# A change to a kernel

A Trainium2 kernel in Tile for eight cores. Each change is traced through the code before it is run; then its result is given, and at the end why.

## The inputs

From the reference program:

~~~python
kernel_name = 'mk_audio_tower_d1_tok_audfeat2048_r4_40c506'
~~~

The reference program's inputs, by name, type and shape, before any split over the cores:

~~~text
x: bfloat16 [64, 4096, 1]
L0_tok_W: bfloat16 [512, 128]
L0_tok_b: bfloat16 [512]
L0_attn_Wq: bfloat16 [3, 512, 512]
L0_attn_Wk: bfloat16 [3, 512, 512]
L0_attn_Wv: bfloat16 [3, 512, 512]
L0_attn_fc_w: bfloat16 [512, 512]
L0_attn_fc_b: bfloat16 [512]
L0_ffn_gate_w: bfloat16 [512, 8]
L0_ffn_w1: bfloat16 [8, 512, 448]
L0_ffn_w2: bfloat16 [8, 448, 512]
L0_ffn_w3: bfloat16 [8, 512, 448]
L0_ffn_sw1: bfloat16 [512, 448]
L0_ffn_sw2: bfloat16 [448, 512]
L0_ffn_sw3: bfloat16 [512, 448]
L0_ffn_expert_bias: bfloat16 [8]
~~~

## The kernel

This version passes the check below. Parts that the changes do not touch are left out, as marked.

~~~python
from contextlib import ExitStack
import ml_dtypes
import numpy as np
from concourse import bass, mybir
from concourse.libnrt import get_dma_mask_from_physical
from concourse.libnrt import ArmIdentity
F32 = mybir.dt.float32
BF = mybir.dt.bfloat16
F16 = mybir.dt.float16
AF = mybir.ActivationFunctionType
ALU = mybir.AluOpType
AX = mybir.AxisListType
I32 = mybir.dt.int32
D = 512
NB = 8
NT = 63
T = NB * NT
TP = 2 * NT
NJ = T // TP
PIECES = [
    (0, 0, D // 2), (0, D // 2, D), (1, 0, D // 2), (1, D // 2, D),
    (2, 0, D // 2), (2, D // 2, D), (3, D // 2, D), (3, 0, D // 2),
]
H = 3
E = 8
HID = 448
EPS = 1e-5
DENSE = 2
SLOTS = {2: (0, 128, 0, 0), 3: (128, 128, 1, 0), 4: (256, 96, 2, 0), 5: (352, 64, 3, 0), 6: (416, 64, 3, 64)}
NS = 480
ROWS = (128, 128, 96, 128)
def input_shard_spec():
    return {"x": (("core_a", "core_b", "hbm"), None, None)}
def _consts():
    n = 128
    ident = np.eye(n)
    tri = np.triu(np.ones((n, n)), 1)
    ones = np.ones((n, n))
    ca = np.concatenate([ident, tri, ones], axis=1).astype(np.float16)
    iota = np.broadcast_to(np.arange(n)[None, :], (n, n)).astype(np.float16)
    owner = np.zeros((4, n))
    slot = np.zeros((n, 4))
    caps = np.where(np.arange(E) < DENSE, 1e9, 0.0)
    for p, (_, w, g, q) in SLOTS.items():
        owner[g, q : q + w] = p
        slot[q : q + w, g] = np.arange(w)
        caps[p] = w
    rows = np.concatenate([np.repeat(np.arange(DENSE)[:, None], n, 1), owner]).reshape(1, -1)
    rowsel = np.zeros((E, E, n))
# ... lines 50 to 59 left out
def _ranks():
    by_rank = {}
    for k in range(512):
        a = ArmIdentity(k, n=512)
        by_rank[a.node_id_4, a.logical] = a.pa
    return by_rank
def kernel(tc, ins, outs):
# ... lines 67 to 70 left out
    names = ("ca", "iota", "rowsel", "cf", "blocks")
    cnp = dict(zip(names, _consts()))
    cdr = {k: nc.inline_tensor(a, name=k + "_d") for k, a in cnp.items()}
    groups = [list(range(8))]
    by_rank = _ranks()
    outf = out[:, :, :].rearrange("(r a) n f -> r (a n) f", r=8)
    with (
# ... lines 78 to 80 left out
        tc.sbuf_pool(name="sm", bufs=4) as sm,
        tc.psum_pool(name="acc", bufs=1) as pacc,
        tc.psum_pool(name="pw", bufs=4) as pw,
        ExitStack() as es,
    ):
        def psum(shape, dt=F32):
            return pw.tile(shape, dt, name="pw", tag="w")
        dts = {"ca": F16, "iota": F16, "rowsel": F16, "cf": F32}
        cs = {k: cp.tile(list(cnp[k].shape), dts[k], name=k) for k in dts}
        ident = cs["ca"][:, 0:128]
# ... lines 91 to 96 left out
        identb = cp.tile([128, 128], BF, name="identb")
        onesb = cp.tile([1, 128], BF, name="onesb")
        blocks = cp.tile([128, TP], BF, name="blocks")
        mhalf = cp.tile([128, 1], F32, name="mhalf")
        v.memset(mhalf[:], -0.5)
        gw = cp.tile([128, 4, E], BF, name="gw")
        ebias = cp.tile([128, E], BF, name="ebias")
        acc = [pacc.tile([128, D], F32, name=f"acc{j}") for j in range(NJ)]
        x2 = ap_.tile([TP, NJ, D], F16, name="x2")
        hS = ap_.tile([128, 4, T], BF, name="hS")
        x2T = ap_.tile([128, 4, T], F16, name="x2T")
        def acc_add(j, lhsT, rhs, cols=slice(0, D), to=None, start=False):
            nc.tensor.matmul(
                (acc[j] if to is None else to)[0 : lhsT.shape[-1], cols], lhsT, rhs,
                start=start, stop=True, skip_group_check=True,
            )
        def stats(js, neg):
            n = len(js)
            st = sm.tile([TP, n, 6], F32, name="bst", tag="bst")
            mv = sm.tile([TP, n, 2], F32, name="bmv", tag="bmv")
            rs = sm.tile([TP, n, 1], F32, name="brs", tag="brs")
            for i, j in enumerate(js):
                v.bn_stats(st[:, i, :], acc[j][0:TP, :])
            for i in range(n):
                v.bn_aggr(mv[:, i, :], st[:, i, :])
            v.tensor_scalar(mv[:, :, 1:2], mv[:, :, 1:2], EPS, None, op0=ALU.add)
            half = mhalf[0:TP, :].unsqueeze(1).to_broadcast([TP, n, 1])
            nc.gpsimd.tensor_tensor(rs[:], mv[:, :, 1:2], half, op=ALU.pow)
            res = []
            for i, j in enumerate(js):
                nm = None
                if j in neg:
                    nm = sm.tile([TP, 1], F32, name="bnm", tag="bnm")
                    nc.gpsimd.tensor_scalar(
                        nm[:], mv[:, i, 0:1], rs[:, i, :], -1.0, op0=ALU.mult, op1=ALU.mult
                    )
                res.append((mv[:, i, :], rs[:, i, :], nm))
            return res
        def normalize(dst, j, mv, rs, nm):
            if nm is None:
                v.tensor_scalar(
                    dst[0:TP, j, :], acc[j][0:TP, :], mv[:, 0:1], rs,
                    op0=ALU.subtract, op1=ALU.mult,
                )
            else:
                nc.scalar.activation(
                    dst[0:TP, j, :], acc[j][0:TP, :], AF.Identity, bias=nm[:], scale=rs
                )
        guA = wp.tile([128, E, 4, 2 * HID], BF, name="guA")
        gu_s = wp.tile([128, 4, 2 * HID], BF, name="gu_s")
        dn_s = wp.tile([128, 4, D], BF, name="dn_s")
        def load_gate_up(gu, w1, w3):
            return [
                nc.sync.dma_start(out=gu[:, :, 0:HID], in_=w1),
                nc.sync.dma_start(out=gu[:, :, HID:512], in_=w3[:, :, 384:448]),
                nc.sync.dma_start(out=gu[:, :, 512:896], in_=w3[:, :, 0:384]),
            ]
        def load_expert(gu, dn, w1, w3, w2):
            return load_gate_up(gu, w1, w3) + [
                nc.sync.dma_start(out=dn[:, 0:3, :], in_=w2[0]),
                nc.sync.dma_start(out=dn[0:64, 3, :], in_=w2[1]),
            ]
        def behind(ins, dmas):
            for d in dmas:
                tc.add_manual_dep(
                    d.ins, ins.ins.name,
                    mybir.DependencyInfo(mybir.DependencyClass.Sync, mybir.DependencyReason.DATA),
                    reason="loads behind the exchanges",
                )
        def expert_src(e):
            if isinstance(e, int) and e < 0:
                w1, w3, w2 = (ins[f"L0_ffn_sw{k}"][:, :].unsqueeze(0) for k in (1, 3, 2))
            else:
                w1, w3, w2 = (ins[f"L0_ffn_w{k}"][bass.ds(e, 1)] for k in (1, 3, 2))
            up = [w.rearrange("o (p c) n -> p (o c) n", c=4) for w in (w1, w3)]
            return (
                *up,
                (
                    w2[:, 0:384, :].rearrange("o (c p) n -> p (o c) n", p=128),
                    w2[:, 384:448, :].rearrange("o p n -> p (o n)"),
                ),
            )
        with tc.sbuf_pool(name="att", bufs=2, side="right") as at:
            bias = at.tile([1, 2, D], BF, name="bias", bufs=1)
            early = ExitStack()
            ea = early.enter_context(tc.sbuf_pool(name="early", bufs=1))
            gm0 = at.tile([128, 8, 1, 2, 128], F16, name="gm0", bufs=1)
            gm = at.tile([128, 8, 2, 2, 128], F16, name="gm", bufs=1)
            gg = at.tile([128, 8, 3, 2, 128], F16, name="gg", bufs=1)
            gm0send = ea.tile([128, 1, 2, 128], F16, name="gm0send", bufs=1)
            gmsend = ea.tile([128, 2, 2, 128], F16, name="gmsend", bufs=1)
            ggsend = ea.tile([128, 3, 2, 128], F16, name="ggsend", bufs=1)
            patchT = ea.tile([128, T + 2], BF, name="patchT", bufs=1)
            tokwT = ea.tile([128, D], BF, name="tokwT", bufs=1)
            xn = ea.tile([TP, NJ, D], F16, name="xn", bufs=1)
            xnT = at.tile([128, 4, T], F16, name="xnT", bufs=1)
            rr = "(p c) e -> p c e"
            with tc.collective(replica_groups=groups, shared_outs=[gm0[:], gm[:], gg[:]], sems=3) as cc:
                xseg = ea.tile([128, NJ, 128], BF, name="xseg", bufs=1)
                tokw = ea.tile([128, 4, 128], BF, name="tokw", bufs=1)
                xa = x[:, :, :]
                v.memset(xseg[96:128, NJ - 1, :], 0)
                nc.sync.dma_start(
                    out=xseg[:, 0:3, :],
                    in_=bass.AP(xa.tensor, 0, [[64, 128], [64 * 128, 3], [1, 128]]),
# ... lines 202 to 205 left out
                )
                nc.sync.dma_start(
                    out=tokw[:], in_=ins["L0_tok_W"][:, :].rearrange("(c p) k -> p c k", p=128)
                )
                nc.scalar.dma_start(out=cs["ca"][:], in_=cdr["ca"][:, :])
                nc.scalar.dma_start(out=bias[:, 0, :], in_=ins["L0_tok_b"][:].unsqueeze(0))
                nc.scalar.dma_start(out=bias[:, 1, :], in_=ins["L0_attn_fc_b"][:].unsqueeze(0))
                pid = nc.sync.partition_id()
                pa = nc.sync.snap((pid // 4) * 256)
                pb = nc.sync.snap((pid % 4) * 128)
                wqs = [ea.tile([128, 4, 256], BF, name=f"wqs{h}", bufs=1) for h in range(3)]
                wvs = [ea.tile([128, 4, 256], BF, name=f"wvs{h}", bufs=1) for h in range(3)]
                wks = [ea.tile([128, 4, 128], BF, name=f"wks{h}", bufs=1) for h in range(3)]
                fcs = ea.tile([128, D], BF, name="fcs", bufs=1)
                for h in range(3):
                    nc.sync.dma_start(
                        out=wqs[h][:],
                        in_=ins["L0_attn_Wq"][h].rearrange(rr, c=4)[:, :, bass.ds(pa, 256)],
                    )
                    nc.sync.dma_start(
                        out=wks[h][:],
                        in_=ins["L0_attn_Wk"][h].rearrange(rr, c=4)[:, :, bass.ds(pb, 128)],
                    )
                nc.sync.dma_start(out=fcs[:], in_=ins["L0_attn_fc_w"][bass.ds(pb, 128), :])
                for h in range(3):
                    nc.sync.dma_start(
                        out=wvs[h][:],
                        in_=ins["L0_attn_Wv"][h].rearrange(rr, c=4)[:, :, bass.ds(pa, 256)],
                    )
                idle = ea.tile([128, D], BF, name="idle", bufs=1)
                v.memset(idle[:], 0)
                pidle = psum([128, D])
                def warm(n):
                    nc.tensor.matmul(pidle[:, 0:n], idle[:, 0:128], idle[:, 0:n], start=True, stop=True)
# ... lines 240 to 244 left out
                def part_mm(lw, rw):
                    p = psum([128, 2, 128])
                    for i in range(2):
                        for dc in range(4):
                            nc.tensor.matmul(
                                p[:, i, :], lw[:, dc, i * 128 : (i + 1) * 128], rw[:, dc, :],
                                start=dc == 0, stop=dc == 3,
                            )
                    return p
                def part(dst, lw, rw, scale=1.0):
                    return nc.scalar.mul(dst, part_mm(lw, rw)[:], scale)
                def gather(k, dst, src):
                    return cc.remote_dma_broadcast_einops(
                        dst[:].rearrange("p r a b c -> p r (a b c)"),
                        src[:].rearrange("p a b c -> p (a b c)"),
                        remote_sem=cc.sems[k], repeat="R p f -> S p R f",
                    )
                def token(j):
                    nc.tensor.matmul(
                        acc[j][:], patchT[:, j * TP : j * TP + 128], tokwT[:], start=False, stop=True
                    )
                def token_bias(j):
                    nc.tensor.matmul(acc[j][:], onesb[:], bias[:, 0, :], start=True, stop=False)
                def turn_xn(j):
                    p = psum([128, 4, TP], F16)
                    for c in range(4):
                        nc.tensor.transpose(
                            p[:, c, :], xn[:, j, c * 128 : (c + 1) * 128], ident[0:TP, 0:TP]
                        )
                    (v.tensor_copy if j % 2 else nc.scalar.copy)(
                        xnT[:, :, j * TP : (j + 1) * TP], p[:]
                    )
                ET = mybir.EngineType
                with tc.manual_schedule(engines={ET.PE, ET.DVE, ET.Activation, ET.Pool}):
                    pt = psum([128, NJ, 128], BF)
                    for j in range(NJ):
                        nc.tensor.transpose(pt[:, j, :], xseg[:, j, :], identb[:])
# ... lines 282 to 307 left out
                    fcT = ea.tile([128, 4, 128], BF, name="fcT", bufs=1)
# ... lines 309 to 327 left out
                def Mw(h, ec, c):
                    g, i = (gm, h - 1) if h else (gm0, 0)
                    return g[:, (ec // 2) * 4 + c, i, ec % 2, :]
                def Gw(h, ec):
                    a = (ec // 2) * 4
                    return gg[:, a : a + 4, h, ec % 2, :]
                def scores(h):
                    QT = at.tile([128, 4, T], F16, name="QT")
# ... lines 336 to 351 left out
                    s = at.tile([TP, NJ, TP], F32, name="sm")
# ... lines 353 to 356 left out
                    nmx = sm.tile([TP, NJ], F32, name="nmx", tag="nmx")
                    den = sm.tile([TP, NJ], F32, name="den", tag="den")
                    v.tensor_reduce(nmx[:], s[:], axis=AX.X, op=ALU.max, negate=True)
                    w = at.tile([TP, NJ, TP], F16, name="w")
# ... lines 361 to 365 left out
                    rec = sm.tile([TP, NJ], F32, name="rec", tag="rec")
                    v.reciprocal(rec[:], den[:])
                    return w, rec
                def values(heads, done=None, before=None, mid=None, after=None):
                    V = {h: at.tile([TP, NJ, D], F16, name="V") for h, _ in heads}
                    steps = [(j, h, wr) for j in range(NJ) for h, wr in heads]
                    def add(i):
                        j, h, (w, _) = steps[i]
                        acc_add(j, w[:, j, :], V[h][:, j, :])
                        if done and h == heads[-1][0]:
                            done(j)
# ... lines 377 to 412 left out
            dnA = wd.tile([128, E, 4, D], BF, name="dnA")
# ... lines 414 to 418 left out
            def turn(j):
                p = psum([128, 4, TP], F16)
                for c in range(4):
                    nc.tensor.transpose(p[:, c, :], x2[:, j, c::4], ident[0:TP, 0:TP])
                return (v.tensor_copy if j == 3 else nc.scalar.copy)(
                    x2T[:, :, j * TP : (j + 1) * TP], p[:]
                )
            lgs = []
            def gate(j):
                if not lgs:
                    bank = psum([128, 2, 2 * TP])
                    lgs.append(bank[0:TP, 1, 0 : NJ * E].rearrange("p (j e) -> p j e", j=NJ))
                    lgs.append(bank[:, 0, :])
                lg = lgs[0]
                for c in range(4):
                    nc.tensor.matmul(
                        lg[:, j, :], x2T[:, c, j * TP : (j + 1) * TP], gw[:, c, :],
                        start=c == 0, stop=c == 3,
                    )
            order = es.enter_context(ExitStack())
            def fix_order(i):
                if i == 4:
                    order.enter_context(
                        tc.manual_schedule(engines={ET.PE, ET.DVE, ET.Activation, ET.Pool})
                    )
            last = []
            def done(j):
                st = stats([j], ())[0]
                if j < NJ - 1:
                    normalize(x2, j, *st)
                else:
                    last.append(st)
            values(
                [(1, wr1), (2, wr2)], done, fix_order,
                mid=lambda i: i == 7 and turn(0),
                after=lambda i: i == 7 and (turn(1), gate(0)),
            )
        with (
            tc.sbuf_pool(name="ffn", bufs=2, side="right", reuse_waits="tile") as fp,
        ):
            def hidden(i, gu, xin, dst, lo=0, hi=T, exp_table=False, later=None, between=None, bank=None,
                       at=None):
                w = hi - lo
                two = psum([128, 2, w]) if 2 * w <= 512 and i < 3 else None
                def chunk(m):
                    if bank is not None:
                        p = bank
                    else:
                        p = psum([128, w]) if two is None else two[:, m // 4, :]
                    for c in range(4):
                        nc.tensor.matmul(
                            p[:, 0:w], gu(c, m), xin[:, c, lo:hi], start=c == 0, stop=c == 3
                        )
                    return p
                n = 64 if i == 3 else 128
                g = chunk(i)
                if between:
                    between()
                u = g[64:128, :] if i == 3 else chunk(4 + i)[:, 0:w]
                if exp_table:
                    th = fp.tile([128, hi - lo], F32, name="th", tag="th", bufs=3)
                    gg = fp.tile([128, T], BF, name="sg", tag="sg", bufs=3)[:, 0 : hi - lo]
                    act = lambda: nc.scalar.activation(th[0:n, :], g[0:n, :], AF.Tanh, scale=0.5)
                    if later is None:
                        act()
                    else:
                        later.append(act)
                    steps = [
                        lambda: v.scalar_tensor_tensor(
                            gg[0:n, :], th[0:n, :], 1.0, g[0:n, :], op0=ALU.add, op1=ALU.mult
                        ),
                        lambda: v.scalar_tensor_tensor(
                            dst[0:n, i, lo:hi], gg[0:n, :], 0.5, u, op0=ALU.mult, op1=ALU.mult
                        ),
                    ]
                    if later is None:
                        for f in steps:
                            f()
                    else:
                        later.extend(steps)
                    return
                sg = fp.tile([128, T], BF, name="sg", tag="sg", bufs=3)
                nc.scalar.activation(sg[0:n, lo:hi], g[0:n, :], AF.Silu)
                if at is not None:
                    v.tensor_tensor(dst[at : at + n, lo:hi], u, sg[0:n, lo:hi], op=ALU.mult)
                elif later is None:
                    v.tensor_tensor(dst[0:n, i, lo:hi], u, sg[0:n, lo:hi], op=ALU.mult)
                else:
                    later.append(
                        lambda: v.tensor_tensor(
                            dst[0:n, i, lo:hi], u, sg[0:n, lo:hi], op=ALU.mult
                        )
                    )
            def rows_down(j, h, dn, cols=slice(0, D), to=None, ks=range(4)):
                for k in ks:
                    n = 64 if k == 3 else 128
                    acc_add(
                        j, h[0:n, k, j * TP : (j + 1) * TP], dn(n, k, cols), cols, to,
                        to is not None and k == 0,
                    )
            def shared_hidden(i, lo, hi, **how):
                hidden(i, lambda c, m: gu_s[:, c, m * 128 : (m + 1) * 128], x2T, hS, lo, hi, **how)
            def shared_down(j, ks=range(4)):
                rows_down(j, hS, lambda n, k, cols: dn_s[0:n, k, cols], ks=ks)
            R = [TP, NJ, E]
            def rt(nm, shape=R, dt=F32):
                return sm.tile(shape, dt, name=nm, tag=nm, bufs=1)
# ... lines 526 to 528 left out
            def first_half(i, **how):
                shared_hidden(i, 0, 2 * TP, exp_table=True, **how)
# ... lines 531 to 542 left out
            def bc(a):
                return a.unsqueeze(2).to_broadcast(R)
# ... lines 545 to 556 left out
            post[1]()
            v.tensor_tensor(sc[:], ex[:], bc(rec[:]), op=ALU.mult)
            post[2]()
            v.tensor_tensor(tt[:], sc[:], ebias[0:TP].unsqueeze(1).to_broadcast(R), op=ALU.add)
            post[4]()
            ix = rt("ix", R, mybir.dt.uint32)
# ... lines 563 to 571 left out
            for k in range(2):
                v.tensor_tensor(
                    sels[k][:], eidx.unsqueeze(1).to_broadcast(R), bc(ixf[:, :, k]), op=ALU.is_equal
                )
            selb = rt("selb", R, F16)
            v.tensor_tensor(selb[:], sels[0][:], sels[1][:], op=ALU.add)
            scm16 = rt("scm16", R, F16)
            v.tensor_tensor(scm16[:], sc[:], selb[:], op=ALU.mult)
            post[8]()
            scm = rt("scm")
            nc.gpsimd.tensor_tensor(scm[:], sc[:], selb[:], op=ALU.mult)
            shared_hidden(1, 2 * TP, T)
            shared_down(0, (0, 1))
# ... lines 585 to 587 left out
            shared_down(0, (3, 2))
            ct = psum([TP, E])
            for j in range(NJ):
                nc.tensor.matmul(
                    ct[:], ones[0:TP, 0:TP], selb[:, j, :], start=j == 0, stop=j == NJ - 1
                )
            RS = [TP, E, E]
# ... lines 595 to 597 left out
            oh = rt("oh", RS)
            v.scalar_tensor_tensor(key[:], ct[:], 8.0, desc8, op0=ALU.mult, op1=ALU.add)
            v.tensor_tensor(
                gt[:], key[:].unsqueeze(1).to_broadcast(RS), key[:].unsqueeze(2).to_broadcast(RS),
                op=ALU.is_gt,
            )
            v.tensor_reduce(pos[:], gt[:], axis=AX.X, op=ALU.add)
            cts = rt("cts", [TP, 1, E])
            v.tensor_copy(cts[:, 0, :], ct[:])
            posd = rt("posd", [E, E])
            posc = rt("posc", [E, 1])
            v.scalar_tensor_tensor(
                posd[:], pos[0:E, :], 1.0, ident[0:E, 0:E], op0=ALU.mult, op1=ALU.mult,
                accum_out=posc[:],
            )
            own = rt("own", [E, (DENSE + 4) * 128], F16)
            def owners(lo, hi):
                lo, hi = lo * 128, hi * 128
                v.tensor_scalar(own[:, lo:hi], owner[:, lo:hi], posc[:], None, op0=ALU.is_equal)
            owners(0, DENSE)
            def rank_rows(src):
                prT = psum([E, NJ, TP], F16)
                for j in range(NJ):
                    nc.tensor.transpose(prT[:, j, :], src[:, j, :], ident[0:TP, 0:TP])
                rT = fp.tile([E, T], F16, name="rT", tag="rT")
                nc.scalar.copy(rT[:], prT[:].rearrange("e j n -> e (j n)"))
                return rT
            def row(k, rT, sel=None):
                p = psum([128, T])
                lhsT = own[:, k * 128 : (k + 1) * 128] if sel is None else sel
                nc.tensor.matmul(p[:], lhsT, rT[:], start=True, stop=True)
                return p
# ... lines 630 to 636 left out
            def by_size(nm, src, n, eng):
                tmp = rt(nm + "t", [TP, n, E, E])
                o = rt(nm, [TP, n, E])
                for a in range(n):
                    eng.tensor_tensor(
                        tmp[:, a], src[:, a, :].unsqueeze(1).to_broadcast(RS), oh[:], op=ALU.mult
                    )
                def finish():
                    v.tensor_reduce(o[:], tmp[:], axis=AX.X, op=ALU.add)
                    return o
                return finish() if eng is v else finish
            idxp = by_size("idxp", eidx.unsqueeze(1), 1, v)
            idxi = rt("idxi", [1, E], I32)
            v.tensor_copy(idxi[:], idxp[0:1, 0, :])
            for f in late_mult:
                f()
            dn2 = fp.tile([128, D], BF, name="dnp", bufs=1)
            h2 = fp.tile([128, T], BF, name="hpair", bufs=1)
            for p in range(DENSE):
                e = nc.sync.value_load(idxi[0:1, p : p + 1], min_val=0, max_val=E - 1)
                nc.sync.dma_start(out=dn2[p * 64 : p * 64 + 64, :], in_=expert_src(e)[2][1])
            class Dense:
                def __init__(self, p, srow, tag="hD", bufs=2):
                    self.p = p
                    self.pair = isinstance(p, int)
                    sb = fp.tile([128, T], F16, name="sb", tag="sb")
                    nc.scalar.copy(sb[:], srow[:])
                    self.xs = fp.tile([128, 4, T], F16, name="xs", tag="xs")
                    for c in range(4):
                        v.tensor_tensor(self.xs[:, c, :], x2T[:, c, :], sb[:], op=ALU.mult)
                    n = 3 if self.pair else 4
                    self.h = fp.tile([128, n, T], BF, name=tag, tag=tag, bufs=bufs)
                def expert(self):
                    p = self.p
                    at = bass.ds(p, 1) if isinstance(p, int) else p
                    self.e = nc.tensor.value_load(idxi[0:1, at], min_val=0, max_val=E - 1)
                    return self
                def hidden(self, i, hi=T):
                    def gu(c, m):
                        w = guA[:, bass.ds(self.e, 1), c, m * 128 : (m + 1) * 128]
                        return w.rearrange("p o n -> p (o n)")
                    if i == 3 and self.pair:
                        hidden(i, gu, self.xs, h2, hi=hi, at=self.p * 64)
                    else:
                        hidden(i, gu, self.xs, self.h, hi=hi)
                def down(self, j, cols=slice(0, D), to=None):
                    def dn(n, k, cols):
                        return dnA[0:n, bass.ds(self.e, 1), k, cols].rearrange("p o n -> p (o n)")
                    rows_down(j, self.h, dn, cols, to, range(3) if self.pair else range(4))
                    if self.pair and self.p:
                        acc_add(j, h2[:, j * TP : (j + 1) * TP], dn2[:, cols], cols, to)
            d0 = Dense(0, row(0, scT))
            r1 = row(1, scT)
            shared_down(2)
            rk = psum([TP, NJ, E])
            nc.tensor.matmul(
                rk[:].rearrange("p j e -> p (j e)"), tri[0:TP, 0:TP],
                selb[:].rearrange("p j e -> p (j e)"), start=True, stop=False,
            )
            for j in range(NJ - 1):
                n = NJ - 1 - j
                nc.tensor.matmul(
                    rk[:, j + 1 :, :], ones[0:TP, 0:TP],
                    selb[:, j, :].unsqueeze(1).to_broadcast([TP, n, E]),
                    start=False, stop=(j == NJ - 2),
                )
            rm = rt("rm")
            rm16 = rt("rm16", R, F16)
            v.scalar_tensor_tensor(rm[:], rk[:], 1.0, selb[:], op0=ALU.add, op1=ALU.mult)
            v.tensor_scalar(rm[:], rm[:], -1.0, None, op0=ALU.add)
            v.tensor_copy(rm16[:], rm[:])
            shared_down(3)
            d0.expert()
            wx = [
                (fp.tile([128, 4, 2 * HID], BF, name=f"gu{i}", bufs=1),
                 fp.tile([128, 4, D], BF, name=f"dn{i}", bufs=1))
                for i in range(3)
            ] + [(gu_s, dn_s)]
            own_w = {}
            def reload(i):
                p = list(SLOTS)[i]
                e = nc.sync.value_load(idxi[0:1, p : p + 1], min_val=0, max_val=E - 1)
                own_w[p] = wx[i]
                load_expert(*own_w[p], *expert_src(e))
            for i in range(4):
                reload(i)
            scB = by_size("scB", scm, NJ, nc.gpsimd)
            rmB = by_size("rmB", rm, NJ, nc.gpsimd)
            d0.hidden(0)
            d1 = Dense(1, r1)
            owners(DENSE, DENSE + 4)
            rT = rank_rows(rm16)
            d0.hidden(1)
            scB, rmB = scB(), rmB()
            d0.hidden(2)
            PT = []
            def combiner(g):
                r = fp.tile([128, T], F16, name="sb", tag="sb")
                nc.scalar.copy(r[:], row(DENSE + g, rT)[:])
                PT.append(fp.tile([128, T], BF, name=f"PT{g}", tag=f"PT{g}", bufs=1))
                v.tensor_scalar(PT[g][:], r[:], c32[:, g : g + 1], None, op0=ALU.is_equal)
            PA = fp.tile([TP, NJ, NS], F16, name="PA", bufs=1)
            def dispatcher(j, eng):
                for p, (s0, w, _, _) in SLOTS.items():
                    eng.tensor_scalar(
                        PA[:, j, s0 : s0 + w], iota[0:TP, 0:w], rmB[:, j, p : p + 1],
                        scB[:, j, p : p + 1], op0=ALU.is_equal, op1=ALU.mult,
                    )
            dispatcher(2, nc.gpsimd)
            dispatcher(3, nc.gpsimd)
            d0.hidden(3)
            dispatcher(0, v)
            d1.expert()
            last_tile = (NJ - 1) * TP
            d1.hidden(0, last_tile)
            combiner(0)
            dispatcher(1, v)
            d1.hidden(1, last_tile)
            combiner(1)
            cp_ = by_size("cp", cts, 1, v)
            over = rt("over", [1, E])
            overm = rt("overm", [1, 1])
            overi = rt("overi", [1, E + 3], I32)
            overp = rt("overp", [1, 2, E])
            overl = rt("overl", [1, 2])
            v.tensor_tensor(over[:], cp_[0:1, 0, :], caps[0:1], op=ALU.subtract)
            v.tensor_reduce(overm[:], over[:], axis=AX.X, op=ALU.max)
            v.tensor_scalar(overi[:, E : E + 1], overm[:], 0.0, None, op0=ALU.is_gt)
            v.tensor_scalar(over[:], over[:], 0.0, None, op0=ALU.is_gt)
            v.tensor_tensor(overp[:, 0, :], over[:], desc8[0:1], op=ALU.mult)
            v.scalar_tensor_tensor(
                overp[:, 1, :], eidx[0:1], 1.0, over[:], op0=ALU.add, op1=ALU.mult
            )
            v.tensor_reduce(overl[:], overp[:], axis=AX.X, op=ALU.max)
            v.tensor_scalar(
                overi[:, E + 1 : E + 2], overl[:, 0:1], -1.0, float(E), op0=ALU.mult, op1=ALU.add
            )
            v.tensor_copy(overi[:, E + 2 : E + 3], overl[:, 1:2])
            d1.hidden(2, last_tile)
            combiner(2)
            d1.hidden(3, last_tile)
            combiner(3)
            d0.down(0)
            d1.down(0)
            order.close()
            anyover = nc.values_load(overi[0:1, E : E + 1], min_val=0, max_val=1)
            with tc.If(anyover > 0):
                caps4 = caps.unsqueeze(1).to_broadcast(R)
                late = rt("late")
                late16 = rt("late16", R, F16)
                v.tensor_tensor(late[:], rmB[:], caps4, op=ALU.is_ge)
                v.tensor_tensor(late16[:], late[:], scB[:], op=ALU.mult)
                lT = rank_rows(late16)
                lo, hi = (
                    nc.values_load(overi[0:1, E + k : E + k + 1], min_val=0, max_val=E - 2 + k)
                    for k in (1, 2)
                )
                with tc.For_i(lo, hi) as p:
                    p = nc.s_assert_within(
                        p, DENSE, E - 1, skip_runtime_bounds_check_because="lo <= p < hi <= E"
                    )
                    sel = rowsel[0:E, bass.ds(p, 1), :].rearrange("e o n -> e (o n)")
                    d = Dense(bass.ds(p, 1), row(0, lT, sel), "hO", 1).expert()
                    for i in range(4):
                        d.hidden(i)
                    for j in range(NJ):
                        d.down(j)
            flat = guA[:].rearrange("p e c n -> p (e c n)")
            ob = flat[0:TP, 0 : NJ * D].rearrange("p (j f) -> p j f", j=NJ)
            used = NJ * D
            recv = []
            for _, lo, hi in PIECES:
                n = 7 * (hi - lo)
                recv.append(flat[:, used : used + n].rearrange("p (r f) -> p r f", r=7))
                used += n
            for i in range(len(SLOTS) - len(wx)):
                gu = flat[:, used : used + 8 * HID].rearrange("p (c n) -> p c n", c=4)
                dn = flat[:, used + 8 * HID : used + 8 * HID + 4 * D]
                wx.append((gu, dn.rearrange("p (c n) -> p c n", c=4)))
                used += 8 * HID + 4 * D
                reload(len(wx) - 1)
            gu1 = flat[:, used : used + 8 * HID].rearrange("p (c n) -> p c n", c=4)
            e = nc.sync.value_load(idxi[0:1, 1:2], min_val=0, max_val=E - 1)
            load_gate_up(gu1, *expert_src(e)[0:2])
            order = es.enter_context(ExitStack())
            order.enter_context(tc.manual_schedule(engines={ET.PE}))
            xgA = fp.tile([128, 4, NS], F16, name="xgA", bufs=1)
            for c in range(4):
                p = psum([128, NS])
                for j in range(NJ):
                    nc.tensor.matmul(
                        p[:], x2[:, j, c::4], PA[:, j, :], start=j == 0, stop=j == NJ - 1
                    )
                (nc.scalar.copy if c % 2 else v.tensor_copy)(xgA[:, c, :], p[:])
            YA = {}
            def slots_hidden(p):
                s0, w, _, _ = SLOTS[p]
                gu = own_w[p][0]
                if w > 64:
                    G = [psum([128, 4, w]), psum([128, 3, w])]
                else:
                    both = psum([128, 7, w])
                    G = [both[:, 0:4, :], both[:, 4:7, :]]
                for m in range(7):
                    for c in range(4):
                        nc.tensor.matmul(
                            G[m // 4][:, m % 4, :], gu[:, c, m * 128 : (m + 1) * 128],
                            xgA[:, c, s0 : s0 + w], start=c == 0, stop=c == 3,
                        )
                sg = fp.tile([128, 4, w], BF, name="sgA", tag="sgA")
                nc.scalar.activation(sg[:], G[0][:], AF.Silu)
                h = fp.tile([128, 4, w], BF, name="hA", tag="hA")
                v.tensor_tensor(h[:, 0:3, :], G[1][:], sg[:, 0:3, :], op=ALU.mult)
                v.tensor_tensor(h[0:64, 3, :], G[0][64:128, 3, :], sg[0:64, 3, :], op=ALU.mult)
                return h
            def last_hidden():
                G = [psum([128, 4, TP]), psum([128, 3, TP])]
                for m in range(7):
                    for c in range(4):
                        nc.tensor.matmul(
                            G[m // 4][:, m % 4, :], gu1[:, c, m * 128 : (m + 1) * 128],
                            d1.xs[:, c, last_tile:T], start=c == 0, stop=c == 3,
                        )
                sg = fp.tile([128, 4, TP], BF, name="sgA", tag="sgA")
                nc.scalar.activation(sg[:], G[0][:], AF.Silu)
                v.tensor_tensor(
                    d1.h[:, :, last_tile:T], G[1][:], sg[:, 0:3, :], op=ALU.mult
                )
                v.tensor_tensor(
                    h2[64:128, last_tile:T], G[0][64:128, 3, :], sg[0:64, 3, :], op=ALU.mult
                )
            def slots_down(p, h):
                _, w, g, q = SLOTS[p]
                if q == 0:
                    YA[g] = fp.tile([128, D], BF, name="YA", tag="YA", bufs=4)
                y = psum([128, D])
                for k in range(4):
                    n = 64 if k == 3 else 128
                    nc.tensor.matmul(
                        y[q : q + w, :], h[0:n, k, :], own_w[p][1][0:n, k, :],
                        start=k == 0, stop=k == 3,
                    )
                nc.scalar.copy(YA[g][q : q + w, :], y[q : q + w, :])
            def combine(j, cols=slice(0, D), to=None):
                for g, n in enumerate(ROWS):
                    acc_add(j, PT[g][0:n, j * TP : (j + 1) * TP], YA[g][0:n, cols], cols, to)
            with tc.collective(replica_groups=groups, shared_outs=recv, sems=len(PIECES)) as cc:
                d0.down(1)
                prev = None
                for p in SLOTS:
                    h = slots_hidden(p)
                    if prev:
                        slots_down(*prev)
                    prev = p, h
                slots_down(*prev)
                for i, (j, lo, hi) in enumerate(PIECES):
                    eng = nc.scalar.copy if i % 2 else v.tensor_copy
                    dst = ob[:, j, lo:hi]
                    cols = slice(lo, hi)
                    if j == NJ - 1 and lo:
                        last_hidden()
                        d0.down(j)
                        w = hi - lo
                        part0 = [fp.tile([128, 2 * TP], F32, name="th", tag="th", bufs=3) for _ in range(2)]
                        halves = [slice(lo, lo + w // 2), slice(lo + w // 2, hi)]
                        for t, c in zip(part0, halves):
                            nc.scalar.copy(t[0:TP, 0 : w // 2], acc[j][0:TP, c])
                        right = psum([128, D])
                        d1.down(j, cols, right)
                        combine(j, cols, right)
                        for t, c in zip(part0, halves):
                            v.tensor_tensor(
                                ob[:, j, c], right[0:TP, c], t[0:TP, 0 : w // 2], op=ALU.add
                            )
                        continue
                    if j == NJ - 1:
                        d1.down(j, cols)
                        combine(j, cols)
                    elif lo == 0:
                        if j > 1:
                            d0.down(j)
                        if j:
                            d1.down(j)
                        combine(j)
                    eng(dst, acc[j][0:TP, cols])
                order.close()
                for arm in tc.SwitchCoreId([mybir.EngineType.Pool, mybir.EngineType.SP], n=512):
                    me = arm.logical % 8
                    rank = [by_rank[arm.node_id_4, arm.logical - me + r] for r in range(8)]
                    masks = [get_dma_mask_from_physical(r.phys, rank[0].phys) for r in rank]
                    if me:
                        for i, (j, lo, hi) in enumerate(PIECES):
                            cc.remote_dma(
                                recv[i][0:TP, me - 1, :], ob[:, j, lo:hi], remote_sem=cc.sems[i],
                                pid=rank[0].pnc, routing_id=rank[0].rid, dma_engine_mask=masks[me],
                            )
                        continue
                    cc.wait_entry_barrier(synchronizes=recv)
                    for i, (j, lo, hi) in enumerate(PIECES):
                        js = slice(j * TP, (j + 1) * TP)
                        cc.wait_inc(
                            cc.sems[i], sum(m.bit_count() for m in masks[1:]),
                            acquire=[recv[i]],
                        )
                        nc.sync.dma_start(out=outf[0, js, lo:hi], in_=ob[:, j, lo:hi])
                        nc.sync.dma_start(
                            out=outf[1:8, js, lo:hi].rearrange("r p f -> p r f"),
                            in_=recv[i][0:TP],
                        )
~~~

## The check

Each version is built for the chip and then run in the instruction-level simulator with its race detector on. The run must end, and the outputs must be finite and agree with the reference within bounds. A version can fail by a data race, a semaphore race, a deadlock, NaN or inf, wrong values, a read of memory that it has not written, or a refusal by the build. The simulator fills memory that was never written with NaN and refuses most reads of bytes that still belong to an earlier tile. Tile gives a tile its slot at its first write; tiles of one tag take their slots in the order in which the code first writes them, while other ready work may be reordered; a deadlock over slots is found when the kernel is built.

## Change 1, to the kernel above

~~~diff
--- before.py
+++ after.py
@@ -19,7 +19,7 @@
 NJ = T // TP
 PIECES = [
     (0, 0, D // 2), (0, D // 2, D), (1, 0, D // 2), (1, D // 2, D),
-    (2, 0, D // 2), (2, D // 2, D), (3, D // 2, D), (3, 0, D // 2),
+    (2, 0, D // 2), (2, D // 2, D), (3, 3 * D // 4, D), (3, D // 2, 3 * D // 4), (3, D // 4, D // 2), (3, 0, D // 4),
 ]
 H = 3
 E = 8
@@ -707,6 +707,9 @@
             v.tensor_copy(rm16[:], rm[:])
             shared_down(3)
             d0.expert()
+            last_tile = (NJ - 1) * TP
+            x0 = fp.tile([128, 4, TP], F16, name="x0", bufs=1)
+            nc.gpsimd.tensor_copy(x0[:], d0.xs[:, :, last_tile:T])
             wx = [
                 (fp.tile([128, 4, 2 * HID], BF, name=f"gu{i}", bufs=1),
                  fp.tile([128, 4, D], BF, name=f"dn{i}", bufs=1))
@@ -722,13 +725,13 @@
                 reload(i)
             scB = by_size("scB", scm, NJ, nc.gpsimd)
             rmB = by_size("rmB", rm, NJ, nc.gpsimd)
-            d0.hidden(0)
+            d0.hidden(0, last_tile)
             d1 = Dense(1, r1)
             owners(DENSE, DENSE + 4)
             rT = rank_rows(rm16)
-            d0.hidden(1)
+            d0.hidden(1, last_tile)
             scB, rmB = scB(), rmB()
-            d0.hidden(2)
+            d0.hidden(2, last_tile)
             PT = []
             def combiner(g):
                 r = fp.tile([128, T], F16, name="sb", tag="sb")
@@ -744,10 +747,9 @@
                     )
             dispatcher(2, nc.gpsimd)
             dispatcher(3, nc.gpsimd)
-            d0.hidden(3)
+            d0.hidden(3, last_tile)
             dispatcher(0, v)
             d1.expert()
-            last_tile = (NJ - 1) * TP
             d1.hidden(0, last_tile)
             combiner(0)
             dispatcher(1, v)
@@ -816,8 +818,10 @@
                 used += 8 * HID + 4 * D
                 reload(len(wx) - 1)
             gu1 = flat[:, used : used + 8 * HID].rearrange("p (c n) -> p c n", c=4)
-            e = nc.sync.value_load(idxi[0:1, 1:2], min_val=0, max_val=E - 1)
-            load_gate_up(gu1, *expert_src(e)[0:2])
+            def reload_dense(p, gu):
+                e = nc.sync.value_load(idxi[0:1, p : p + 1], min_val=0, max_val=E - 1)
+                load_gate_up(gu, *expert_src(e)[0:2])
+            reload_dense(1, gu1)
             order = es.enter_context(ExitStack())
             order.enter_context(tc.manual_schedule(engines={ET.PE}))
             xgA = fp.tile([128, 4, NS], F16, name="xgA", bufs=1)
@@ -849,21 +853,21 @@
                 v.tensor_tensor(h[:, 0:3, :], G[1][:], sg[:, 0:3, :], op=ALU.mult)
                 v.tensor_tensor(h[0:64, 3, :], G[0][64:128, 3, :], sg[0:64, 3, :], op=ALU.mult)
                 return h
-            def last_hidden():
+            def last_hidden(d, gu, xin):
                 G = [psum([128, 4, TP]), psum([128, 3, TP])]
                 for m in range(7):
                     for c in range(4):
                         nc.tensor.matmul(
-                            G[m // 4][:, m % 4, :], gu1[:, c, m * 128 : (m + 1) * 128],
-                            d1.xs[:, c, last_tile:T], start=c == 0, stop=c == 3,
+                            G[m // 4][:, m % 4, :], gu[:, c, m * 128 : (m + 1) * 128],
+                            xin[:, c, :], start=c == 0, stop=c == 3,
                         )
                 sg = fp.tile([128, 4, TP], BF, name="sgA", tag="sgA")
                 nc.scalar.activation(sg[:], G[0][:], AF.Silu)
                 v.tensor_tensor(
-                    d1.h[:, :, last_tile:T], G[1][:], sg[:, 0:3, :], op=ALU.mult
+                    d.h[:, :, last_tile:T], G[1][:], sg[:, 0:3, :], op=ALU.mult
                 )
                 v.tensor_tensor(
-                    h2[64:128, last_tile:T], G[0][64:128, 3, :], sg[0:64, 3, :], op=ALU.mult
+                    h2[d.p * 64 : d.p * 64 + 64, last_tile:T], G[0][64:128, 3, :], sg[0:64, 3, :], op=ALU.mult
                 )
             def slots_down(p, h):
                 _, w, g, q = SLOTS[p]
@@ -885,6 +889,8 @@
                 prev = None
                 for p in SLOTS:
                     h = slots_hidden(p)
+                    if not prev:
+                        reload_dense(0, wx[0][0])
                     if prev:
                         slots_down(*prev)
                     prev = p, h
@@ -893,25 +899,21 @@
                     eng = nc.scalar.copy if i % 2 else v.tensor_copy
                     dst = ob[:, j, lo:hi]
                     cols = slice(lo, hi)
-                    if j == NJ - 1 and lo:
-                        last_hidden()
-                        d0.down(j)
+                    if j == NJ - 1:
+                        if PIECES[i - 1][0] != j:
+                            last_hidden(d0, wx[0][0], x0)
+                            last_hidden(d1, gu1, d1.xs[:, :, last_tile:T])
+                            d0.down(j)
                         w = hi - lo
-                        part0 = [fp.tile([128, 2 * TP], F32, name="th", tag="th", bufs=3) for _ in range(2)]
-                        halves = [slice(lo, lo + w // 2), slice(lo + w // 2, hi)]
-                        for t, c in zip(part0, halves):
-                            nc.scalar.copy(t[0:TP, 0 : w // 2], acc[j][0:TP, c])
-                        right = psum([128, D])
-                        d1.down(j, cols, right)
-                        combine(j, cols, right)
-                        for t, c in zip(part0, halves):
-                            v.tensor_tensor(
-                                ob[:, j, c], right[0:TP, c], t[0:TP, 0 : w // 2], op=ALU.add
-                            )
-                        continue
-                    if j == NJ - 1:
-                        d1.down(j, cols)
-                        combine(j, cols)
+                        own = psum([128, D]) if lo else None
+                        if lo:
+                            t = fp.tile([128, 2 * TP], F32, name="th", tag="th", bufs=3)
+                            nc.scalar.copy(t[0:TP, 0:w], acc[j][0:TP, cols])
+                        d1.down(j, cols, own)
+                        combine(j, cols, own)
+                        if lo:
+                            v.tensor_tensor(dst, own[0:TP, cols], t[0:TP, 0:w], op=ALU.add)
+                            continue
                     elif lo == 0:
                         if j > 1:
                             d0.down(j)
~~~

### Trace

1. The diff, hunk by hunk.
   - `PIECES`: row tile 3 becomes four quarters, (384,512), (256,384), (128,256), (0,128). There are 10 pieces instead of 8.
   - New tile `x0`, [128,4,126] F16 in `fp`, filled by `nc.gpsimd.tensor_copy` from `d0.xs[:, :, 378:504]`. `last_tile` moves up.
   - `d0.hidden(0..3)` now stop at column 378.
   - `reload_dense(p, gu)` replaces the inline load of `gu1`.
   - `last_hidden(d, gu, xin)` is parameterised and writes `h2[d.p*64 : d.p*64+64]`.
   - After `slots_hidden(2)`, `reload_dense(0, wx[0][0])` refills `gu0`.
   - The row-tile-3 tail is rewritten: `own` is a PSUM tile, `t` one "th" tile per piece, and the last piece accumulates in `acc[3]`.

2. Piece geometry. `used` starts at NJ*D = 2048. The six old pieces take 7*256 each (10752) and the four quarters 7*128 each (3584), so `used` = 16384, as before the change. One expert follows, 3584+2048, to 22016, then `gu1` to 25600. `guA` has 8*4*896 = 28672 elements per partition. All slices lie inside.

3. Semaphores. `sems=len(PIECES)` gives 10, and sender and receiver both index `cc.sems[i]` with the same enumeration. The wait is `sum(m.bit_count() for m in masks[1:])`, with one remote DMA per sender and piece, so each semaphore meets its own count. No semaphore is shared by two pieces. The Trainium skill gives 256 hardware semaphores per core; two more are a small step.

4. Who writes `x0`, and does its source still live? `Dense.__init__` for d0 writes all four `xs[:, c, :]` over all T on VectorE. The copy on GpSimd comes later in the manual order and depends on those writes. Both operands are SBUF, so the PSUM ban on GpSimd is untouched. "xs" has two slots: d0, d1, then the Dense inside `tc.If` takes d0's slot. That third tile would destroy `d0.xs` before the tail; the tail reads `x0` instead, and the release of `d0.xs` includes the copy among its readers. `d1.xs` keeps the second slot.

5. Does anything read `d0.h` or `h2` columns 378..503 too early? `hidden` with hi=378 has w=378, so `two` is None and each PSUM tile is [128,378], 1512 bytes, one bank. It writes `dst[0:n, i, 0:378]`, and for i=3 `h2[0:64, 0:378]`. Readers: `d0.down(0)`, `d0.down(1)`, `d0.down(2)` stop at 378; `d1.down(0..2)` read `h2` below 378. The first reader above is `d0.down(3)` for `h`, and `d1.down(3, ...)` for `h2`. Both come after the two `last_hidden` calls, which write `h[:, 0:3, 378:504]` and `h2` rows 0:64 and 64:128. Every byte is covered. The Dense in the `If` has `pair` False and leaves `h2` alone.

6. `last_hidden(d0, wx[0][0], x0)`. The layout from `load_gate_up` is w1 in 0:448, w3 384:448 in 448:512, w3 0:384 in 512:896. Thus m=0..3 gives gates and, in rows 64:128 of m=3, the last up chunk; m=4..6 gives up chunks. The products pair correctly. The write to `h2[0:64]` takes PSUM rows 64:128 and SBUF rows 0:64: only one SBUF tensor input and one PSUM input, within the VectorE limit that the Trainium skill states on its PSUM page. `xin[:, c, :]` has 126 columns for both arguments.

7. The refill of `gu0`: could it overwrite weights still needed? `own_w[2] = wx[0]`, and only `slots_hidden(2)` reads its gate-up half. The refill is written after that call, so the DMAs carry a write-after-read dependency on those matmuls. `slots_down(2, h)` reads `own_w[2][1]`, the down half, which is not touched. Expert index: `idxi[0:1, 0:1]`, the same entry that d0 loads on TensorE. SP waits for TensorE there; TensorE up to that point needs only loads issued earlier, so no cycle forms.

8. The tail by hand.
   - i=6: `PIECES[5][0]` = 2, so both `last_hidden` calls and `d0.down(3)` run. w=128; `t` takes `acc[3][:, 384:512]`; `own` is started by k=0 of d1's down with `to is not None`; k=1, 2, the `h2` product and `combine` add; VectorE stores `own + t`.
   - i=7, 8: `PIECES[i-1][0]` = 3, no recomputation; a new `own` and `t` each.
   - i=9: lo=0, `own` is None; d1's down and `combine` add into `acc[3][:, 0:128]`, and `eng` = scalar copy.

   `acc[3]` thus gets d0 once, and each column gets d1 and the slots once. The copies to `t` precede the additions in the same bank; Tile serializes those same-bank accesses.

9. Slots in the tail. Four PSUM tiles for the two `last_hidden` calls, then three `own`, through 4 slots. G tiles are freed by Silu and two products, `own` by the VectorE addition; none waits for a later TensorE instruction. "sgA" has two slots for d0 and d1. "th" has three for the three `t`, each 128 of 252 columns. No circular wait appears.

10. Does the name `own` break anything? It rebinds the F16 tile that `row` and `owners` read through the closure. Their calls are all traced earlier. None follows.

11. Space. `x0` adds 1008 bytes per partition. Weights and activations: 57344+7168+4096+32768+4096+4032+4032 = 113536. `fp` sums to about 84200 with padding. The constants are about 4 to 7 KiB, the small tiles about 7 to 8 KiB. That lies close to the roughly 212992 usable bytes, but the width of `cf` (in `_consts`, partly left out) and several `rt` tiles are in left-out lines. The exact total cannot be formed, so a refusal for space stays open.

12. Weighing. Dataflow, counts, bank sharing and slot order all close. The riskiest new access is the refill of `gu0`, closed by its place after `slots_hidden(2)` and by the down half being a separate tile. The residual doubt is the additional KiB of `x0` in a nearly full SBUF. The forecast is a pass, with a refusal by the build as the runner-up.

Verdict before the run: it passes the check (chance of passing: 70 in 100).

### Result

The version passed the check.

## Why change 1 passed

A near version deadlocked:

~~~text
concourse.bass_interp.DeadlockException: Deadlock detected!
Tile xs_1303 (needed by I-1247, BassTileConditionalBlock from kernel.py::783) is waiting for a slot of tag 'xs' (without tag= or offset=, a tile's tag is its name) of pool 'ffn' (bufs=2); all of that tag's slots are held by xs_1056, xs_932.
If the tiles on a line above must be live at the same time, raise bufs= for their tag or give some of them another tag.
Core 0, ins I-1390, InstDMACopy from kernel.py::150 deadlocked waiting for instruction I-1325, InstMatmult from kernel.py::469 to complete in instruction I-1390
[cut]
~~~

From that version to this one:

~~~diff
--- before.py
+++ after.py
@@ -709,4 +709,6 @@
             d0.expert()
             last_tile = (NJ - 1) * TP
+            x0 = fp.tile([128, 4, TP], F16, name="x0", bufs=1)
+            nc.gpsimd.tensor_copy(x0[:], d0.xs[:, :, last_tile:T])
             wx = [
                 (fp.tile([128, 4, 2 * HID], BF, name=f"gu{i}", bufs=1),
@@ -852,5 +854,5 @@
                 v.tensor_tensor(h[0:64, 3, :], G[0][64:128, 3, :], sg[0:64, 3, :], op=ALU.mult)
                 return h
-            def last_hidden(d, gu):
+            def last_hidden(d, gu, xin):
                 G = [psum([128, 4, TP]), psum([128, 3, TP])]
                 for m in range(7):
@@ -858,5 +860,5 @@
                         nc.tensor.matmul(
                             G[m // 4][:, m % 4, :], gu[:, c, m * 128 : (m + 1) * 128],
-                            d.xs[:, c, last_tile:T], start=c == 0, stop=c == 3,
+                            xin[:, c, :], start=c == 0, stop=c == 3,
                         )
                 sg = fp.tile([128, 4, TP], BF, name="sgA", tag="sgA")
@@ -900,6 +902,6 @@
                     if j == NJ - 1:
                         if PIECES[i - 1][0] != j:
-                            last_hidden(d0, wx[0][0])
-                            last_hidden(d1, gu1)
+                            last_hidden(d0, wx[0][0], x0)
+                            last_hidden(d1, gu1, d1.xs[:, :, last_tile:T])
                             d0.down(j)
                         w = hi - lo
~~~

The place most likely to break is tag "xs" in pool `ffn`, which has two slots. `Dense.__init__` allocates one per object: d0, d1, and the Dense inside `tc.If(anyover > 0)`. The third needs d0's slot, so every reader of `d0.xs` must be able to finish before that conditional block.

The change moves row tile 3 of d0's hidden layer into the tail. In the near version `last_hidden` read `d.xs[:, c, last_tile:T]` for d0, a matmul written after the `If`. The `If` then waited for d0's slot, while the tail's matmul came behind the `If`. The message names the slot wait: tile `xs_1303`, needed by the BassTileConditionalBlock, waits for a slot of 'xs' (bufs=2), held by `xs_1056` and `xs_932`; in the printed code only d0 and d1 allocate that tag before the block, so these are their tiles. d1's also stays held, since its tail columns are read late, as in the kernel before the change.

The line that keeps this version right is `nc.gpsimd.tensor_copy(x0[:], d0.xs[:, :, last_tile:T])`, placed right after `d0.expert()`, with `last_hidden(d0, wx[0][0], x0)` reading the copy. The last reads of `d0.xs` are then that copy and `d0.hidden(3, last_tile)`, both before the `If`. The deciding rule is that a new tile of a tag waits until a slot's last reader is done: the message shows the wait, and the repair shows that moving the last read before the block ends it.

The trace in hindsight. The forecast was right. Step 4 decided it: it counted three "xs" tiles on two slots and named the copy to `x0`. It put the danger as "would destroy `d0.xs`"; in fact Tile holds the slot until its last reader, so the build deadlocks instead.

Step 9 counts the tail's PSUM tiles rightly: four for `last_hidden` and three `own`, since the piece with lo=0 takes none.

Step 11 could not form a total, resting on left-out lines of `_consts` and some `rt` tiles; the pass settles that space suffices. Its figure of about 84200 for `fp` is the padded sum of the printed tiles without `x0`; with `x0` it is about 85250. Steps 2, 3, 5, 7 and 8 agree with the code: ten semaphores, `gu1` ending at 25600 of 28672, and `gu0` refilled after its one reader. What a chip does is not run.

To carry over. When a change moves a read of a tile past a conditional block that allocates another tile of the same tag, count the tag's slots against the tiles still to be read after the block; a copy into a tile of its own tag, taken before the block, frees the slot.
